# A change to a kernel

A Trainium2 kernel in raw Bass. Each change is traced through the code before it is run; then its result is given, and at the end why.

## The inputs

From the reference program:

~~~python
kernel_name = 'mk_macaron_d1_jaxref_r4_edfe48'
_drawn_inputs = setup_inputs
def setup_inputs(seed: int=0):
    np.random.seed(seed)
    _w = jnp.asarray
    def _L0_attn_setup():
        import jax, jax.numpy as jnp
        import numpy as np
        B, T, D = (2, 512, 256)
        H = 16
        HD = D // H
        WINDOW = 128
        N_GLOBAL = 1
        SCALE = 1.0 / np.sqrt(HD)
        def _attend_mask(T):
            idx = jnp.arange(T)
            dist = jnp.abs(idx[:, None] - idx[None, :])
            attend = dist <= WINDOW
            glb = idx < N_GLOBAL
            attend = attend | glb[:, None] | glb[None, :]
            return attend
        key = jax.random.key(seed)
        ks = jax.random.split(key, 5)
        scale_w = 1.0 / np.sqrt(D)
        return {'x': jax.random.normal(ks[0], (B, T, D), dtype=jnp.float32), 'Wq': jax.random.normal(ks[1], (D, D), dtype=jnp.float32) * scale_w, 'Wk': jax.random.normal(ks[2], (D, D), dtype=jnp.float32) * scale_w, 'Wv': jax.random.normal(ks[3], (D, D), dtype=jnp.float32) * scale_w, 'Wo': jax.random.normal(ks[4], (D, D), dtype=jnp.float32) * scale_w}
    _L0_attn_in = _L0_attn_setup()
    def _L0_ffn_setup():
        import jax, jax.numpy as jnp
        import numpy as np
        CAPACITY_FACTOR = 1.25
        key = jax.random.key(seed)
        ks = jax.random.split(key, 6)
        B, S, H, E = (4, 1024, 256, 8)
        scale = 1.0 / np.sqrt(H)
        return {'tokens': jax.random.normal(ks[0], (B, S, H), dtype=jnp.float32), 'gate_w': jax.random.normal(ks[1], (E, H), dtype=jnp.float32) * scale, 'w1': jax.random.normal(ks[2], (E, H, H), dtype=jnp.float32) * scale, 'b1': jax.random.normal(ks[3], (E, H), dtype=jnp.float32) * 0.01, 'w2': jax.random.normal(ks[4], (E, H, H), dtype=jnp.float32) * scale, 'b2': jax.random.normal(ks[5], (E, H), dtype=jnp.float32) * 0.01}
    _L0_ffn_in = _L0_ffn_setup()
    _d = {'L0_attn_x': _L0_attn_in['x'], 'L0_attn_Wq': _L0_attn_in['Wq'], 'L0_attn_Wk': _L0_attn_in['Wk'], 'L0_attn_Wv': _L0_attn_in['Wv'], 'L0_attn_Wo': _L0_attn_in['Wo'], 'L0_ffn_gate_w': _L0_ffn_in['gate_w'], 'L0_ffn_w1': _L0_ffn_in['w1'], 'L0_ffn_b1': _L0_ffn_in['b1'], 'L0_ffn_w2': _L0_ffn_in['w2'], 'L0_ffn_b2': _L0_ffn_in['b2']}
    _x0 = _d['L0_attn_x']
    _d['L0_attn_x'] = jax.random.normal(jax.random.fold_in(jax.random.key(seed), 1), (4, 2048, 256), dtype=_x0.dtype)
    del _x0
    return _d
def setup_inputs(seed=0):
    import zlib
    import numpy as np
    out = dict(_drawn_inputs(seed))
    spreads = {}
    factors = {}
    for name, (base, spread) in spreads.items():
        noise = np.random.default_rng([zlib.crc32(name.encode()), seed]).standard_normal(out[name].shape)
        drawn = base * np.exp(spread * noise) if base else spread * noise
        out[name] = jnp.asarray(drawn.astype(out[name].dtype))
    for name, factor in factors.items():
        out[name] = (out[name] * factor).astype(out[name].dtype)
    return out
~~~

## The kernel

This version passes the check below. Parts that the changes do not touch are left out, as marked.

~~~python
import concourse.bass as bass
from concourse import mybir
from contextlib import ExitStack
FP32 = mybir.dt.float32
BF16 = mybir.dt.bfloat16
I32 = mybir.dt.int32
ALU = mybir.AluOpType
ACT = mybir.ActivationFunctionType
AX = mybir.AxisListType
B, T, D = 4, 2048, 256
H, HD = 16, 16
E = 8
N = B * T
CAPACITY = int(1.25 * N / E)
EPS = 1e-5
LOGIT_SCALE = 0.25
WINDOW = 128
P = 128
NT = T // P
KC = D // P
HG = 4
NG = H // HG
SP = 32
VW = HD + 1
WIN = 2 * WINDOW + SP
TERMS = 6
KROWS = HD * TERMS
SROWS = KROWS + 3
MASKED = -1.0e30
C_IDENT = 0
C_BAND = C_IDENT + P
C_PICK = C_BAND + 3 * WIN
C_DIAG = C_PICK + NG * SP
C_RANK = C_DIAG + H * VW
C_LOWEST = C_RANK + E
C_END = C_LOWEST + 1
def build(nc, x, wqk, wback, wv, wo, gate, w1, b1, w2, b2, consts, x1, out):
    ctx = ExitStack()
    with ctx:
        def sb(name, shape, dt=FP32):
            return ctx.enter_context(nc.sbuf_tensor(name, shape, dt))
        q_stack = [sb(f"q_stack{i}", [P, HG, T], BF16) for i in range(2)]
        k_stack = [sb(f"k_stack{i}", [P, HG, T + 2 * WINDOW], BF16) for i in range(2)]
# ... lines 44 to 57 left out
        rest = sb("rest", [P, 512])
        wqk_sb = sb("wqk_sb", [P, NG, KC, P])
        wback_sb = sb("wback_sb", [P, NG, D])
        wv_sb = sb("wv_sb", [P, KC, D + HD])
        wo_sb = sb("wo_sb", [P, KC, D + E])
        gate_sb = sb("gate_sb", [P, KC, E])
        con = sb("con", [P, C_END])
        ones = sb("ones", [P, P])
        neg_half = sb("neg_half", [P, 4])
        v0_all = sb("v0_all", [P, H * VW])
        o_raw = sb("o_raw", [P, 4 * P])
        glob_term = sb("glob_term", [P, 4, HG, VW])
        recip = sb("recip", [P, 4, HG])
        s0T = sb("s0T", [P, NT, H])
        row_max = sb("row_max", [P, 2, HG, NT])
# ... lines 73 to 93 left out
        wqk_raw = probs_flat[:, 0:NG * KC * P]
# ... lines 95 to 106 left out
        rank = con[:, C_RANK:C_RANK + E]
        v_heads = v_sb[:, :, :].rearrange("p t (h c) -> p t h c", c=VW)
        v_gates = v_sb[:, :, H * VW:H * VW + E]
        banks = [ctx.enter_context(nc.psum_tensor(f"bank{i}", [P, 512], FP32)) for i in range(8)]
        a_ring, b_ring, o_bank, misc = banks[0:3], banks[3:5], banks[5], banks[6:8]
        names = ["setup_in", "ident_in", "wqk_in", "pick_in", "ones_ready", "wo_in", "half_ready", "x_first0", "x_first1", "x_first2", "x_first3", "x_ring0", "x_ring1", "x_ring2",
                 "wqk_ready", "pads_ready", "k_ones", "v_pads", "wback_in",
                 "stats_ready", "moments_ready", "eps_added", "rstd_ready", "shift_ready", "xn_ready",
                 "base_ready", "logits_in", "move_ready", "moved", "fold_ready",
                 "misc_full0", "misc_full1", "misc_free0", "misc_free1",
                 "peak_ready", "peak0_ready", "sg_ready", "pg_ready", "pg_pads",
                 "row_copied", "row_recip", "row_ready", "first_row", "s0_ready",
                 "piece1_ready", "piece2_ready", "piece3_ready", "rest_ready", "stack0", "stack1", "stack2", "stack3",
# ... lines 120 to 124 left out
        sems = {n: ctx.enter_context(nc.semaphore(n)) for n in names}
        nums = [s.num for s in sems.values()]
        assert max(nums) - min(nums) + 1 == len(nums)
        S = sems
        def reset():
            nc.all_engine_barrier(sems_to_clear=range(min(nums), max(nums) + 1))
        def route(logits, flags):
            L = B * NT
# ... lines 133 to 136 left out
            def wide(r):
                return r.unsqueeze(2).to_broadcast([P, L, E])
# ... lines 139 to 143 left out
                    def step(ins):
                        done[0] += 1
                        ins.then_inc(S["dve_step"], 1)
                        dve.wait_ge(S["dve_step"], done[0])
# ... lines 148 to 154 left out
                    def pick_first_largest(values, selected, a):
                        step(dve.tensor_reduce(row[0], values, AX.X, ALU.max))
                        step(dve.tensor_tensor(a, values, wide(row[0]), ALU.is_equal))
                        step(dve.tensor_tensor(a, a, rank_all, ALU.mult))
                        step(dve.tensor_reduce(row[1], a, AX.X, ALU.max))
                        step(dve.tensor_tensor(selected, rank_all, wide(row[1]), ALU.is_equal))
# ... lines 161 to 175 left out
                def _(act):
                    act.wait_ge(S["dve_step"], 2)
                    act.activation(tmp[1], tmp[0], ACT.Exp).then_inc(S["act_step"], 1)
                @block.tensor
                def _(pe):
                    pe.wait_ge(S["dve_step"], 18)
                    pe.matmul(misc[0][:, 0:E], ones[:, :], chosen, start=True, stop=True)\
                      .then_inc(S["pe_step"], 1)
# ... lines 184 to 187 left out
                def _(sp):
                    load(sp)
                @block.vector
                def _(dve):
                    dve.wait_ge(S["x_ring0"], 16)
                    for t in range(4):
                        dve.bn_stats(stats[:, t, :], x_ring[0][:, t, 0:D]).then_inc(S["stats_ready"], 1)
                    for t in range(4):
                        dve.wait_ge(S["stats_ready"], t + 1)
                        dve.bn_aggr(mean_var[:, 0, t, :], stats[:, t, :]).then_inc(S["moments_ready"], 1)
                    dve.wait_ge(S["rstd_ready"], 1)
                    for t in range(4):
                        dve.tensor_scalar(xn[:, t, :], x_ring[0][:, t, 0:D], mean_var[:, 0, t, 0:1],
                                          rstd[:, 0, t:t + 1], ALU.subtract, ALU.mult)\
                           .then_inc(S["xn_ready"], 1)
                @block.gpsimd
                def _(pool):
                    pool.wait_ge(S["moments_ready"], 4)
                    pool.tensor_scalar(var_eps[:, :], mean_var[:, 0, :, 1], EPS, None, ALU.add)\
                        .then_inc(S["eps_added"], 1)
                    pool.wait_ge(S["eps_added"], 1)
                    pool.tensor_tensor(rstd[:, 0, :], var_eps[:, :], neg_half[:, :], ALU.pow)\
                        .then_inc(S["rstd_ready"], 1)
                @block.tensor
                def _(pe):
                    for p in range(2):
                        pe.wait_ge(S["xn_ready"], 2 * p + 2)
                        for k in range(KC):
                            for t in range(2):
                                last = pe.transpose(misc[p][:, (2 * k + t) * P:(2 * k + t + 1) * P],
                                                    xn[:, 2 * p + t, k * P:(k + 1) * P], ident)
                        last.then_inc(S[f"misc_full{p}"], 1)
                @block.scalar
                def _(act):
                    for p in range(2):
                        act.wait_ge(S[f"misc_full{p}"], 1)
                        act.activation(xnT[:, :, 2 * P * p:2 * P * (p + 1)],
                                       misc[p][:, :].rearrange("p (k n) -> p k n", k=KC), ACT.Copy)
# ... lines 226 to 234 left out
            def chunk_of(dram, c):
                return dram.rearrange("b t d -> (b t) d").rearrange("(c t p) d -> c p t d", t=4, p=P)[
                    bass.ds(c, 1)].rearrange("o p t d -> p (o t) d")
# ... lines 238 to 245 left out
                            def _(sp):
                                for to, frm in ((w1_sb, w1[bass.ds(e, 1)].rearrange("o p k n -> p (o k) n")),
                                                (w2_sb, w2[bass.ds(e, 1)].rearrange("o p k n -> p (o k) n")),
                                                (b1_sb, b1[bass.ds(e, 1)].rearrange("o p k -> p (o k)")),
                                                (b2_sb, b2[bass.ds(e, 1), :])):
                                    sp.dma_start(to, frm).then_inc(S["setup_in"], 16)
# ... lines 252 to 268 left out
                            def _(act):
                                act.wait_ge(S["setup_in"], 64)
                                for f in range(KC):
                                    act.wait_ge(S["pe_step"], f + 1)
                                    act.activation(hT[:, f, :], banks[f][:, :], ACT.Silu,
                                                   bias=b1_sb[:, f:f + 1]).then_inc(S["act_step"], 2)
                            @block.gpsimd
                            def _(pool):
                                pool.tensor_copy(weight, wts[:, bass.ds(c * 4, 4), bass.ds(e, 1)]
                                                 .rearrange("p t o -> p (t o)")).then_inc(S["pool_step"], 1)
                            @block.vector
                            def _(dve):
                                dve.wait_ge(S["pool_step"], 1)
                                for t in range(4):
                                    dve.wait_ge(S["pe_step"], KC + t + 1)
                                    dve.scalar_tensor_tensor(out=x_ring[0][:, t, 0:D], in0=banks[2 + t][:, 0:D],
                                                             scalar=weight[:, t:t + 1], in1=x_ring[0][:, t, 0:D],
                                                             op0=ALU.mult, op1=ALU.add)
# ... lines 287 to 289 left out
                    def _(sp):
                        sp.dma_start(chunk_of(dst, c), x_ring[0][:, :, 0:D]).then_inc(S["stored"], 16)
                        sp.wait_ge(S["stored"], 16)
                reset()
        LAG_B, LAG_PV = NT + 4, NT + 7
        LAG_TURN = LAG_PV + 4
        STACK_DMAS = 2 * TERMS
        MAX_STACKED = 16 * 3
        WARM = 36
        BUSY_XT = ((0, 4), (0, 5), (0, 8), (0, 3))
        BUSY_QK = (3, 4, 0, 0)
        BUSY_A = ((0, 0, 0, 1),)
        Q_TERMS = (0, 0, 1, 1, 0, 2)
        K_TERMS = (0, 1, 1, 0, 2, 0)
        def band_count(n):
            g, j = divmod(n, NT)
            return g * (2 * NT - 2) + min(1 + 2 * j, 2 * NT - 2)
        def pv_count(n, part):
            g, i = divmod(n, NT)
            return g * (3 * NT - 2) + min(3 * i + part, 3 * NT - 2)
        def window(j):
            return (P if j == 0 else 0), (2 * P if j == NT - 1 else 3 * P)
        QK_AT = (-43, -28, -10, 5, 25, 43, 52, 68, 83, 102, 117, 133, 149, 165, 178, 198)
        QK_APART = (2, 2, 2, 2, 2, 2, 1, 3, 1, 1, 1, 1, 1, 1, 2, 2)
        STACK_LAG = 22
        FILLING = 7
        LEFT_AT = {'COPY': 0, 'REST': 1, 'PIECE2': 4, 'PIECE3': 5}
        VALUES_AT = (36, 47, 56, 61, 70, 80, 88, 93)
        VALUES_APART = (2, 1, 1, 2, 2, 1, 1, 0)
        VALUES_AT_OPENING = (36, 47, 56, 61, 71, 80, 88, 94)
        VALUES_APART_OPENING = (1, 1, 1, 2, 2, 1, 1, 0)
        LOGITS_LAG = -2
        FIRST_AT = (-18, -3, 15, 33, 54, 63, 96, 111, 130)
        FIRST_AT_OPENING = (17, 22, 32, 44, 54, 55, 102, 112, 133)
        FIRST_APART = (1, 2, 1, 0, 0, 0, 0, 1, 0)
        EARLY_AT = (-79, -64, -49, -31)
        EARLY = {'LOAD': -20, 'MOMENTS': (1, 3, 5, 7), 'RSTD': 7, 'NORM': (12, 14, 16, 18), 'XT': 19}
        EARLY_AT_OPENING = (-62, -55, -42, -33)
        NORM_LATER = 3
        XT_AT_OPENING = (-40, -31, -24, 6)
        QK_AT_OPENING = (-38, -30, 1, 14, 25, 39, 52, 68, 84, 101, 123, 133, 153, 161, 178, 198)
        OPENING = {'ORDER_HEADS': -55, 'WBACK': -52, 'FOLD': 174, 'K_ONES': 45,
                   'FILL': 20, 'QK_APART': 1, 'STACK': 4, 'STACKS': 12}
        LATE_AT = (99, 115, 131, 146)
        LATE_AT_END = (51, 66, 83, 100)
        LATE = {'LOAD': -6, 'TURN_ATTN': 1, 'PROJECT': ((7, 8, 10, 10), (12, 12, 14, 14)),
                'BASE': 0, 'MOMENTS': (12, 17, 19, 21), 'RSTD': 23, 'STORE': 19}
        OUT_AT = (0, 0, 3, 3, 0, -1, -1, 0, 2, -1, 1, 0, 0, 0, 3, 4)
        OUT = {'TURN': 0, 'ADD': 0, 'RECIP': 1, 'MULT': 1}
        MAX_AT = {'KEY0': -1, 'TURN_MAX': 1, 'MAX': 2, 'PIECES': 3, 'P0': -1, 'EXP0': 6}
        def stages(nb, first):
            opens, begins, ends = {}, {}, {}
            def opening(quarter, *event):
                opens.setdefault(quarter, []).append(event)
            def begin(quarter, *event):
                begins.setdefault(quarter, []).append(event)
            def end(quarter, *event):
                ends.setdefault(quarter, []).append(event)
            BATCH, GROUP = 4 * NT * NG, 4 * NT
# ... lines 349 to 356 left out
            for i, (phase, b, c, at) in enumerate(order):
                plan = EARLY if phase == "EARLY" else LATE
                end(at + plan["LOAD"] if b or phase == "LATE" else -96, "LOAD", i)
                if phase == "LATE":
# ... lines 361 to 368 left out
                    end(at + LATE["BASE"], "BASE", i)
                    end(at + LATE["STORE"], "STORE", i)
                for t in range(4):
                    quarter = plan["MOMENTS"][t]
                    if (phase, b, c) == ("LATE", nb - 1, 3):
                        quarter = LATE["PROJECT"][t // 2][KC * (t % 2) + KC - 1] + 1
                    end(at + quarter, "MOMENTS", i, t)
                end(at + plan["RSTD"], "RSTD", i)
                if phase == "EARLY":
                    for t in range(4):
                        opening(at + EARLY["NORM"][t] + (0 if b else NORM_LATER), "NORM", i, t)
                    turn = at + EARLY["XT"] if b else XT_AT_OPENING[c]
                    for p in range(2):
                        begin(turn, "XT", i, p)
                        opening(turn + 1, "XT_IN", i, p)
            for n in range(NG * nb):
                b, g = divmod(n, NG)
                for c in range(4):
                    at, apart = BATCH * b + QK_AT[4 * g + c], QK_APART[4 * g + c]
# ... lines 388 to 418 left out
            for b in range(nb):
# ... lines 420 to 431 left out
                for stage, at in enumerate(FIRST_AT if b else FIRST_AT_OPENING):
# ... lines 433 to 435 left out
                    at += int(FIRST_APART[stage] * (FIRST_PARTS[stage] - 1)) + 1
                    opening(at, "FIRST_OUT" if stage == 2 else "FIRST_IN", b, stage)
                    if stage == 2:
                        end(at, "FIRST_IN", b, stage)
            end(OPENING["FILL"], "FILL")
            if first:
                end(OPENING["ORDER_HEADS"], "ORDER_HEADS")
                for i in range(2 * HG):
                    end(OPENING["K_ONES"] + 8 * i, "K_ONES", *divmod(i, HG))
                for half in range(2):
                    begin(OPENING["FOLD"] + 16 * half, "FOLD", half)
                    opening(OPENING["FOLD"] + 16 * half + 1, "FOLD_IN", half)
                at = BATCH * nb + 7
                for op in range(ROUTE_OPS):
                    end(at + 4 * op, "ROUTE", op)
                end(max(at + 4 * ROUTE_OPS, BATCH * nb + 4 * LAG_B) + 4, "COUNT")
            return order, opens, begins, ends
        ROUTE_OPS = 19
        ROUTED = B * NT + (B - 1) * NT
        FIRST_PARTS = (4, 4, 4, 1, 1, 1, 1, 4, 1)
        FILLS = ("XT", "TURN_ATTN", "PROJECT", "QK", "TURN_MAX", "TURN", "VALUES", "FIRST", "FOLD")
        PARTED = ("PROJECT", "QK", "VALUES", "FIRST")
        EMPTIED = {"XT_IN": "XT", "TURN_ATTN_IN": "TURN_ATTN", "PROJECT_IN": "PROJECT", "REST": "QK", "QK_COPY": "QK", "PIECES": "TURN_MAX",
# ... lines 459 to 500 left out
        def attend(nb, dram, batch_at, tiles_at, first):
# ... lines 502 to 512 left out
            def bank_of(*key):
                return misc[place[key][0]]
            def filled(*key):
                m, n = place[key]
                return S[f"misc_full{m}"], n + 1
            def emptied(*key):
                m, n = place[key]
                return S[f"misc_free{m}"], n + 1
            def claim(pe, *key):
                m, n = place[key]
                if n:
                    pe.wait_ge(S[f"misc_free{m}"], n)
            def full_sem(*key):
                return S[f"misc_full{place[key][0]}"]
            def free_sem(*key):
                return S[f"misc_free{place[key][0]}"]
            def drained(kind, n):
                if kind == "COPY_OUT":
                    return 4 * n + 3 + LAG_PV > NT * NG * nb
                return order[n][1] == nb - 1
            def x_tiles(i):
                if i in slot_of:
                    return x_ring[slot_of[i][0]][:, :, 0:D]
                return attn[:, 4 * order[i][2]:4 * order[i][2] + 4, :]
            def x_loaded(i):
                if i in slot_of:
                    m, n = slot_of[i]
                    return S[f"x_ring{m}"], 16 * (n + 1)
                return S[f"x_first{order[i][2]}"], 16
            def rows(array, i):
                _, b, c, _ = order[i]
                return array[batch_at(b), 512 * c:512 * (c + 1), :].rearrange("o (t p) d -> p (o t) d", p=P)
            def turned(i):
                _, b, c, _ = order[i]
                return xnT[:, :, 512 * c:512 * (c + 1)]
            def normed(i):
                return S["xn_ready"], 4 * early_count[i + 1]
            def on_vector(i):
                return first and order[i][1] == 0
            def gates(i):
                return x_ring[slot_of[i][0]][:, :, D:D + E]
            def route_view():
                flat = xnT[:, :, :].rearrange("p k n -> p (k n)")
                wide = [flat[:, ROUTED * E * i:ROUTED * E * (i + 1)].rearrange("p (t e) -> p t e", e=E)
                        for i in range(4)]
                rows = [flat[:, ROUTED * (4 * E + i):ROUTED * (4 * E + i + 1)] for i in range(3)]
                return all_logits[:, 0:ROUTED, :], wide, rows
            def stack_sem(x):
                return S[f"stack{x % 4}"]
            def stacked(x):
                return 16 * STACK_DMAS * (x // 4 + 1)
            with nc.Block() as block:
                @block.sync
                def _(sp):
                    if first:
                        sp.dma_start(x_tiles(0), rows(dram, 0)).then_inc(S["x_first0"], 16)
                        sp.dma_start(ident, consts[:, C_IDENT:C_IDENT + P]).then_inc(S["ident_in"], 16)
                        sp.dma_start(wqk_raw, wqk.rearrange("p g k n -> p (g k n)")).then_inc(S["wqk_in"], 16)
                        sp.dma_start(x_tiles(1), rows(dram, 1)).then_inc(S["x_first1"], 16)
                        for dst, src in (
# ... lines 573 to 583 left out
                    for kind, *n in events:
# ... lines 585 to 598 left out
                        elif kind == "WBACK":
# ... lines 600 to 602 left out
                            for half in range(2):
                                sp.dma_start(wback_sb[64 * half:64 * (half + 1), :, :].rearrange("p g d -> p (g d)"),
                                             wback[64 * half:64 * (half + 1), :, :]
                                             .rearrange("(h d) g n -> d h (g n)", h=HG)).then_inc(S["wback_in"], 16)
                        elif kind == "STACK":
                            g, c = n
# ... lines 609 to 613 left out
                            for piece, ready in enumerate(("piece1_ready", "piece2_ready", "piece3_ready")):
                                sp.wait_ge(S[ready], i + 1)
                                for t in range(TERMS):
# ... lines 617 to 620 left out
                                    if K_TERMS[t] == piece and not (first and g == 0 and t):
                                        sp.dma_start(k_stack[g % 2][at, :, k_cols], pieces[i % 2][64:128, piece, :])\
                                          .then_inc(stack_sem(i), 16)
                        elif kind == "MAX":
                            g, = n
                            sp.wait_ge(*emptied("TURN_MAX", g))
                            for i in range(3):
                                sp.dma_start(q_stack[g % 2][KROWS + i:KROWS + i + 1, :, :], neg_max[i][:, :])\
                                  .then_inc(S["max_stacked"], 16)
                        elif kind == "STORE":
                            i, = n
                            for t in range(4):
                                sp.wait_ge(*emptied("PROJECT", i, t))
                            sp.dma_start(rows(out, i), x_tiles(i)).then_inc(store_of[i][0], 16)
                    for m in range(3):
                        laps = [lap for s, lap in store_of.values() if s is S[f"stored{m}"]]
# ... lines 637 to 639 left out
                def _(pe):
                    def keep_busy(count):
                        for _ in range(count):
                            pe.matmul(o_bank[:, 0:P], ones[:, :], ones[:, :], start=True, stop=True)
# ... lines 644 to 647 left out
                    for kind, *n in events:
# ... lines 649 to 708 left out
                        elif kind == "QK":
                            g, c, part = n
                            half, k = divmod(part, KC)
                            if part == 0:
                                if g == 0 and first:
                                    keep_busy(BUSY_QK[c])
                                if g == 0 and c == 0 and first:
                                    pe.wait_ge(S["wqk_ready"], 1)
                                pe.wait_ge(*emptied("XT", early_index[g // NG, c], 1))
                                claim(pe, "QK", g, c)
# ... lines 719 to 740 left out
                        elif kind == "FIRST":
# ... lines 742 to 753 left out
                            elif stage == 1:
                                if part == 0:
                                    pe.wait_ge(*emptied("FIRST", b, 0))
                                    pe.wait_ge(S["wback_in"], 32 * (b + 1))
                                    claim(pe, "FIRST", b, stage)
                                k, half = divmod(part, 2)
# ... lines 760 to 791 left out
                            elif stage == 6:
                                pe.wait_ge(*emptied("VALUES", b, 0))
                                pe.wait_ge(S["v_pads"], 1)
                                claim(pe, "FIRST", b, stage)
                                last = pe.matmul(m[:, 0:H * VW], ones[0:1, :], v_sb[0:1, 0, 0:H * VW],
# ... lines 797 to 814 left out
                        elif kind == "A":
# ... lines 816 to 819 left out
                            if first and n == 0 and h == 0:
                                pe.wait_ge(S["pads_ready"], 1)
                            if h == 0 and t in (0, 3, 7, 11):
                                i = 4 * g + (t + 1) // 4
# ... lines 824 to 844 left out
                        elif kind == "B":
                            n, h = n
                            g, j = divmod(n, NT)
                            c0, c1 = window(j)
                            if j == 0 and h == 0:
                                pe.wait_ge(S["max_stacked"], MAX_STACKED * (g + 1))
                                if first and g < 2:
                                    pe.wait_ge(S["k_ones"], HG * (g + 1))
                            i = HG * n + h
                            if i >= len(b_ring):
                                pe.wait_ge(S["exp_ready"], i - len(b_ring) + 1)
                            for s in range(4):
                                start, final = max(c0, SP * s), min(c1, SP * s + WIN)
                                last = pe.matmul(
                                    b_ring[i % len(b_ring)][SP * s:SP * (s + 1), start:final],
                                    k_stack[g % 2][0:SROWS, h, WINDOW + P * j + SP * s:WINDOW + P * j + SP * (s + 1)],
                                    q_stack[g % 2][0:SROWS, h, P * (j - 1) + start:P * (j - 1) + final],
                                    start=True, stop=True)
                            last.then_inc(S["b_full"], 1)
# ... lines 864 to 900 left out
                def _(act):
                    if first:
                        act.wait_ge(S["half_ready"], 1)
                        act.activation(warm[:, :], neg_half[:, 0:1], ACT.Identity)
                        act.wait_ge(S["pads_ready"], 1)
                    for kind, *n in events:
                        if kind == "NORM" and not on_vector(n[0]):
                            i, t = n
                            if t == 0:
                                act.wait_ge(S["shift_ready"], i + 1)
                                if early_count[i]:
                                    act.wait_ge(*filled("XT", early[early_count[i] - 1], 1))
                            act.activation(xn[:, t, :], x_tiles(i)[:, t, :], ACT.Identity,
                                           bias=shift[:, i % 2, t:t + 1], scale=rstd[:, i % 2, t:t + 1])\
                               .then_inc(S["xn_ready"], 1)
                        elif kind == "ORDER_HEADS":
                            act.wait_ge(S["wqk_in"], 16)
                            act.activation(
                                wqk_sb[:, :, :, :].rearrange("p g k (x d h) -> p (g k x) d h", x=2, h=HG),
                                wqk_raw.rearrange("p (x h d) -> p x d h", h=HG, d=HD), ACT.Copy)\
                               .then_inc(S["wqk_ready"], 1)
                        elif kind == "FOLD_IN":
                            half, = n
                            act.wait_ge(*filled("FOLD", half))
                            if half == 0:
                                act.activation(wo_turned[:, :, :],
                                               bank_of("FOLD", 0)[:, :].rearrange("p (k n) -> p k n", k=KC), ACT.Copy)\
                                   .then_inc(free_sem("FOLD", 0), 1)
                            else:
                                act.activation(gate_sum[:, :], bank_of("FOLD", 1)[:, E * KC:E * (KC + 1)], ACT.Copy)\
                                   .then_inc(S["fold_ready"], 1)
# ... lines 932 to 934 left out
                        elif kind == "XT_IN":
                            i, p = n
                            act.wait_ge(*filled("XT", i, p))
                            act.activation(turned(i)[:, :, 2 * P * p:2 * P * (p + 1)],
                                           bank_of("XT", i, p)[:, :].rearrange("p (k n) -> p k n", k=KC),
                                           ACT.Copy).then_inc(free_sem("XT", i, p), 1)
                        elif kind == "TURN_ATTN_IN" and not drained(kind, n[0]):
                            i, p = n
# ... lines 943 to 946 left out
                            act.activation(attnT[:, p, :, :],
                                           bank_of("TURN_ATTN", i, p)[:, :].rearrange("p (k n) -> p k n", k=KC),
                                           ACT.Copy).then_inc(free_sem("TURN_ATTN", i, p), 1)
                        elif kind == "PIECE1":
                            g, c = n
# ... lines 952 to 980 left out
                        elif kind == "VALUES_IN":
# ... lines 982 to 985 left out
                            act.activation(v_heads[:, t, :, 0:HD],
                                           bank_of("VALUES", b, t)[:, 0:D + HD].rearrange("p (h c) -> p h c", c=HD),
                                           ACT.Copy).then_inc(free_sem("VALUES", b, t), 1)
                        elif kind == "FIRST_OUT":
                            b, stage = n
# ... lines 991 to 993 left out
                        elif kind == "FIRST_IN" and n == [0, 1] and first:
                            m = bank_of("FIRST", 0, 1)
                            act.wait_ge(*filled("FIRST", 0, 1))
                            act.activation(uw[:, :, :], m[:, 0:KC * SP].rearrange("p (k c) -> p k c", k=KC),
                                           ACT.Copy).then_inc(free_sem("FIRST", 0, 1), 1)
                        elif kind == "FIRST_IN" and n == [0, 3] and first:
                            m = bank_of("FIRST", 0, 3)
                            act.wait_ge(*filled("FIRST", 0, 3))
                            turned_rows = m[:, :].rearrange("p (c g e) -> p g c e", c=4, g=4)
                            act.activation(s0T[:, :, :].rearrange("p (g c) h -> p g c h", g=4),
                                           turned_rows[:, :, :, H:2 * H], ACT.Copy).then_inc(S["s0_ready"], 1)
                            act.activation(sg_arg, m[:, :].rearrange("p (m e) -> p m e", m=NT)[:, :, 0:H], ACT.Copy)\
                               .then_inc(free_sem("FIRST", 0, 3), 1)
# ... lines 1007 to 1018 left out
                        elif kind == "B":
                            n, h = n
                            g, j = divmod(n, NT)
                            c0, c1 = window(j)
                            if n >= 4 and h == 0:
                                act.wait_ge(S["pv_done"], pv_count(n - 3, 0))
                            i = HG * n + h
                            act.wait_ge(S["b_full"], i + 1)
                            act.activation(probs[:, j % 4, h, c0:c1], b_ring[i % len(b_ring)][:, c0:c1],
                                           ACT.Exp, scale=LOGIT_SCALE).then_inc(S["exp_ready"], 1)
                        elif kind == "K_ONES":
                            stack, h = n
                            act.activation(k_stack[stack][KROWS:SROWS, h, :].rearrange("p (a b) -> p a b", b=P),
                                           ones[KROWS:SROWS, :].unsqueeze(1)
                                           .to_broadcast([SROWS - KROWS, (T + 2 * WINDOW) // P, P]),
                                           ACT.Copy).then_inc(S["k_ones"], 1)
                        elif kind == "ROUTE" and n[0] == 1:
                            _, wide, _ = route_view()
                            act.wait_ge(S["route_step"], 2)
                            act.activation(wide[1], wide[0], ACT.Exp).then_inc(S["route_exp"], 1)
                        elif kind == "COPY_OUT" and not drained(kind, n[0]):
                            n, = n
                            act.wait_ge(S["pv_done"], pv_count(4 * n + 3, 2))
                            if n:
                                act.wait_ge(*filled("TURN", n - 1))
                            act.activation(o_raw[:, :], o_bank[:, :], ACT.Copy).then_inc(S["o_copied"], 1)
                @block.gpsimd
                def _(pool):
                    for kind, *n in events:
                        if kind == "RSTD":
# ... lines 1049 to 1072 left out
                            else:
# ... lines 1074 to 1083 left out
                                                   ALU.subtract).then_inc(S["moved"], 1)
                                pool.wait_ge(S["moved"], 2 * late + 2)
                                pool.wait_ge(S["rstd_ready"], i + 1)
                                pool.tensor_tensor(logits[1][:, tiles_at(b, c), :], late_move[:, :, :],
                                                   rstd[:, i % 2, :].unsqueeze(2).to_broadcast([P, 4, E]), ALU.mult)\
                                    .then_inc(S["shift_ready"], 1)
                        elif kind == "FILL":
                            pool.memset(v_heads[:, :, 0:H, HD], 1.0).then_inc(S["v_pads"], 1)
                        elif kind == "LOGITS":
                            b, c = n
                            pool.wait_ge(*emptied("VALUES", b, 4 * c + 3))
                            pool.tensor_copy(logits[0][:, tiles_at(b, c), :], v_gates[:, 4 * c:4 * c + 4, :])\
                                .then_inc(S["logits_in"], 1)
# ... lines 1097 to 1153 left out
                        elif kind == "GLOB":
# ... lines 1155 to 1162 left out
                            pool.tensor_tensor(
# ... lines 1164 to 1166 left out
                                p0[:, g % 2, 4 * quartet:4 * quartet + 4, :].unsqueeze(3)
                                .to_broadcast([P, 4, HG, VW]), ALU.mult).then_inc(S["glob_ready"], 1)
                @block.vector
                def _(dve):
                    if first:
                        dve.memset(ones[:, :], 1.0).then_inc(S["ones_ready"], 1)
                        dve.memset(neg_half[:, :], -0.5).then_inc(S["half_ready"], 1)
                        for m in b_ring:
                            dve.memset(m[:, :], 0.0)
                        dve.memset(wv_sb[:, :, D + E:], 0.0)
                        for s in range(2):
                            dve.memset(k_stack[s][0:KROWS, :, 0:WINDOW], 0.0)
                            last = dve.memset(k_stack[s][0:KROWS, :, WINDOW + T:], 0.0)
                        last.then_inc(S["pads_ready"], 1)
                    for kind, *n in events:
                        if kind == "MOMENTS":
                            i, t = n
                            phase, b, c, _ = order[i]
                            if t == 0 and phase == "EARLY":
                                dve.wait_ge(*x_loaded(i))
                            if t == 0 and i >= 2:
# ... lines 1188 to 1247 left out
                            dve.wait_ge(S["compared"], 1)
                            dve.tensor_reduce(small[0:1, 0:1], within[:, :, :].rearrange("p r e -> p (r e)"),
                                              AX.X, ALU.max).then_inc(S["found"], 1)
                            dve.wait_ge(S["found"], 1)
                            dve.tensor_copy(any_kept[:, :], small[0:1, 0:1]).then_inc(S["found"], 1)
                            dve.wait_ge(S["found"], 2)
                        elif kind == "PROJECT_IN":
                            i, t = n
                            if t == 0:
                                dve.wait_ge(*x_loaded(i))
                                dve.wait_ge(S["base_ready"], i - early_count[i] + 1)
                            dve.wait_ge(*filled("PROJECT", i, t))
                            wide = x_ring[slot_of[i][0]][:, t, :]
# ... lines 1261 to 1282 left out
                        elif kind == "FIRST_IN":
# ... lines 1284 to 1325 left out
                            elif stage == 8:
                                dve.tensor_copy(o0_row, m[0:1, 0:H * VW]).then_inc(done, 1)
                                dve.wait_ge(*emptied("FIRST", b, 8))
                                heads = o0_row.rearrange("p (h c) -> p h c", c=VW)
                                dve.reciprocal(small[0:1, 48:48 + H], heads[:, :, HD]).then_inc(S["row_recip"], 1)
                                dve.wait_ge(S["row_recip"], b + 1)
                                dve.tensor_tensor(o0_norm[:, :, :], heads[:, :, 0:HD],
# ... lines 1333 to 1384 left out
                        elif kind == "OUT_RECIP":
                            n, = n
                            dve.wait_ge(S["o_added"], n + 1)
                            sums = bank_of("TURN", n)[:, 0:4 * HG * VW].rearrange("p (t h c) -> p t h c", h=HG, c=VW)
                            dve.reciprocal(recip[:, :, :], sums[:, :, :, HD]).then_inc(S["recip_ready"], 1)
                        elif kind == "OUT_MULT":
                            n, = n
# ... lines 1392 to 1456 left out
def chunked(w):
    return w.reshape(w.shape[0] // P, P, w.shape[1]).transpose(1, 0, 2)
def kernel(**inputs):
# ... lines 1460 to 1479 left out
    for name, array in laid.items():
        arrays[f"in_{name}"] = np.ascontiguousarray(array)
        args[name] = nc.dram_tensor(f"in_{name}", array.shape, FP32, kind="ExternalInput").ap()
    x1 = nc.dram_tensor("x1_scratch", (B, T, D), FP32, kind="Internal").ap()
    out = nc.dram_tensor("out_x", (B, T, D), FP32, kind="ExternalOutput").ap()
# ... lines 1485 to 1488 left out
~~~

## The check

Each version is built for the chip and then run in the instruction-level simulator with its race detector on. The run must end, and the outputs must be finite and agree with the reference within bounds. A version can fail by a data race, a semaphore race, a deadlock, NaN or inf, wrong values, a read of memory that it has not written, or a refusal by the build. The simulator fills memory that was never written with NaN and refuses most reads of bytes that still belong to an earlier tile. The race detector takes semaphore waits and drains, with what follows from them, as order. Queue order serves between TensorE's matmuls and transposes, except in the row-tile case below; on another engine it does not order a compute instruction's write after an earlier compute instruction's read, whatever the distance. It also counts as data races, when nothing orders them, two engines on one PSUM bank and 32-partition quadrant, reads included; two matmuls from different row tiles of one tiling mode into one bank and quadrant; and two Pool instructions in which different Q7 cores both read or both write the same 16 partitions, the cores being counted from each operand's start partition. A wait on an engine's compute instruction covers its earlier compute instructions. Most reads of SBUF or PSUM bytes last written under another tensor's name are refused, padding included.

## Change 1, to the kernel above

~~~diff
--- before.py
+++ after.py
@@ -324,8 +324,7 @@
         FIRST_APART = (1, 2, 1, 0, 0, 0, 0, 1, 0)
         EARLY_AT = (-79, -64, -49, -31)
         EARLY = {'LOAD': -20, 'MOMENTS': (1, 3, 5, 7), 'RSTD': 7, 'NORM': (12, 14, 16, 18), 'XT': 19}
-        EARLY_AT_OPENING = (-62, -55, -42, -33)
-        NORM_LATER = 3
+        EARLY_AT_OPENING = (-62, -52, -44, -35)
         XT_AT_OPENING = (-40, -31, -24, 6)
         QK_AT_OPENING = (-38, -30, 1, 14, 25, 39, 52, 68, 84, 101, 123, 133, 153, 161, 178, 198)
         OPENING = {'ORDER_HEADS': -55, 'WBACK': -52, 'FOLD': 174, 'K_ONES': 45,
@@ -376,7 +375,7 @@
                 end(at + plan["RSTD"], "RSTD", i)
                 if phase == "EARLY":
                     for t in range(4):
-                        opening(at + EARLY["NORM"][t] + (0 if b else NORM_LATER), "NORM", i, t)
+                        opening(at + EARLY["NORM"][t], "NORM", i, t)
                     turn = at + EARLY["XT"] if b else XT_AT_OPENING[c]
                     for p in range(2):
                         begin(turn, "XT", i, p)
@@ -913,12 +912,6 @@
                             act.activation(xn[:, t, :], x_tiles(i)[:, t, :], ACT.Identity,
                                            bias=shift[:, i % 2, t:t + 1], scale=rstd[:, i % 2, t:t + 1])\
                                .then_inc(S["xn_ready"], 1)
-                        elif kind == "ORDER_HEADS":
-                            act.wait_ge(S["wqk_in"], 16)
-                            act.activation(
-                                wqk_sb[:, :, :, :].rearrange("p g k (x d h) -> p (g k x) d h", x=2, h=HG),
-                                wqk_raw.rearrange("p (x h d) -> p x d h", h=HG, d=HD), ACT.Copy)\
-                               .then_inc(S["wqk_ready"], 1)
                         elif kind == "FOLD_IN":
                             half, = n
                             act.wait_ge(*filled("FOLD", half))
@@ -1026,12 +1019,6 @@
                             act.wait_ge(S["b_full"], i + 1)
                             act.activation(probs[:, j % 4, h, c0:c1], b_ring[i % len(b_ring)][:, c0:c1],
                                            ACT.Exp, scale=LOGIT_SCALE).then_inc(S["exp_ready"], 1)
-                        elif kind == "K_ONES":
-                            stack, h = n
-                            act.activation(k_stack[stack][KROWS:SROWS, h, :].rearrange("p (a b) -> p a b", b=P),
-                                           ones[KROWS:SROWS, :].unsqueeze(1)
-                                           .to_broadcast([SROWS - KROWS, (T + 2 * WINDOW) // P, P]),
-                                           ACT.Copy).then_inc(S["k_ones"], 1)
                         elif kind == "ROUTE" and n[0] == 1:
                             _, wide, _ = route_view()
                             act.wait_ge(S["route_step"], 2)
@@ -1087,6 +1074,9 @@
                                 pool.tensor_tensor(logits[1][:, tiles_at(b, c), :], late_move[:, :, :],
                                                    rstd[:, i % 2, :].unsqueeze(2).to_broadcast([P, 4, E]), ALU.mult)\
                                     .then_inc(S["shift_ready"], 1)
+                        elif kind == "K_ONES":
+                            stack, h = n
+                            pool.memset(k_stack[stack][KROWS:SROWS, h, :], 1.0).then_inc(S["k_ones"], 1)
                         elif kind == "FILL":
                             pool.memset(v_heads[:, :, 0:H, HD], 1.0).then_inc(S["v_pads"], 1)
                         elif kind == "LOGITS":
@@ -1251,6 +1241,11 @@
                             dve.wait_ge(S["found"], 1)
                             dve.tensor_copy(any_kept[:, :], small[0:1, 0:1]).then_inc(S["found"], 1)
                             dve.wait_ge(S["found"], 2)
+                        elif kind == "ORDER_HEADS":
+                            dve.wait_ge(S["wqk_in"], 16)
+                            dve.tensor_copy(
+                                wqk_sb[:, :, :, :].rearrange("p g k (x d h) -> p (g k x) d h", x=2, h=HG),
+                                wqk_raw.rearrange("p (x h d) -> p x d h", h=HG, d=HD)).then_inc(S["wqk_ready"], 1)
                         elif kind == "PROJECT_IN":
                             i, t = n
                             if t == 0:
~~~

### Trace

1. The hunks, in order.
- Hunk 1: `EARLY_AT_OPENING` goes from (-62, -55, -42, -33) to (-62, -52, -44, -35) and `NORM_LATER` is removed. This moves MOMENTS, RSTD and NORM of batch 0.
- Hunk 2: NORM of batch 0 loses the +3 offset. It touches `xn`, `xn_ready` and the place of NORM against XT.
- Hunk 3: ORDER_HEADS leaves ScalarE (`wqk_raw` to `wqk_sb`, `wqk_in`, `wqk_ready`).
- Hunk 4: K_ONES leaves ScalarE (`k_stack` partitions 96:99, `ones`, `k_ones`).
- Hunk 5: K_ONES becomes a Pool memset of 1.0 into the same rows.
- Hunk 6: ORDER_HEADS becomes a VectorE `tensor_copy` with the same operands and semaphores.

2. The quarters of batch 0, new against old, with MOMENTS at +(1,3,5,7), RSTD at +7 and NORM at +(12,14,16,18).
- c=0, at -62: MOMENTS -61..-55, RSTD -55. NORM was -47,-45,-43,-41 and is now -50,-48,-46,-44. XT at -40.
- c=1, at -52 (was -55): MOMENTS -51,-49,-47,-45, RSTD -45. NORM -40,-38,-36,-34, unchanged since -55+3 = -52. XT at -31.
- c=2, at -44 (was -42): MOMENTS -43,-41,-39,-37, RSTD -37. NORM was -27,-25,-23,-21 and is now -32,-30,-28,-26. XT at -24.
- c=3, at -35 (was -33): MOMENTS -34..-28, RSTD -28. NORM was -18..-12 and is now -23,-21,-19,-17. XT at 6.
The loads of batch 0 stay at -96 by `end(at + plan["LOAD"] if b or phase == "LATE" else -96, "LOAD", i)`.

3. Does NORM of chunk i overwrite `xn` before the transposes of chunk i-1 have read it? `xn[:, t, :]` is a single buffer of four tiles. The printed ScalarE form guards it at t == 0 with `act.wait_ge(*filled("XT", early[early_count[i] - 1], 1))`. With `first` and batch 0, `on_vector(i)` is true, so NORM runs on VectorE, and that branch is left out.
- Chunk 1: NORM t=0 opens quarter -40, and XT(0) begins in quarter -40, as in the old code.
- Chunk 2: NORM t=0 now opens quarter -32, one quarter before XT(1) begins at -31. It used to come four quarters after.
- Chunk 3: NORM t=0 at -23 follows XT(2) at -24.
Chunk 2 is the only new inversion.

4. Can that inversion close a cycle? The events form one list, but each engine walks it in its own queue, so a VectorE wait at -32 on a TensorE fill at -31 is met if XT(1) needs nothing that VectorE issues after -32.
- XT(1) needs `xn_ready` for chunk 1: `normed(i)` is `4 * early_count[i + 1]` = 8, reached by NORM at -34, which is earlier in VectorE's queue.
- XT(1, p) also runs `claim`, which waits on `misc_free{m}` for the previous tenant of the bank. The fills before it include XT(0, 0) and XT(0, 1) at -40, freed by ScalarE's XT_IN at -39, and QK(0, 0) from -38 with `QK_APART` 1.
- QK is emptied by REST or QK_COPY after the four parts, near -34. This precedes -32 on whichever engine runs it.
- PIECE2 and PIECE3 fall later, but `EMPTIED` does not list them as freeing QK.
- WBACK is a load at -52, FIRST starts at 17 and QK(0, 1) at -30, so no other printed fill lies between.
The placement lines (388 to 418 and 459 to 500) are left out. On the printed offsets there is no cycle, with a margin of one or two quarters.

5. Is the two-slot `mean_var`/`rstd`/`shift` ring (`i % 2`) still respected? MOMENTS(2, 0) at -43 writes slot 0, whose last reader NORM(0, 3) now sits at -44. In the old code these were the end of -41 and the opening of -41. MOMENTS(3, 0) ends quarter -34 and NORM(1, 3) opens quarter -34, so the reader still comes first in the list. The retiming was needed for exactly this order. RSTD(2) at -37 and RSTD(3) at -28 follow the moments they consume.

6. Where ORDER_HEADS lands on VectorE. It ends quarter -55, after MOMENTS(0, 3), and before NORM(0, 0) at -50. It waits `wqk_in` >= 16, and the third DMA of the sync queue, `sp.dma_start(wqk_raw, ...)`, has no wait before it, so VectorE cannot stall for ever. Both operands are fp32 SBUF, start at partition 0 and have three free dims: (g k x) = 16, d = 16, h = 4, which is 1024 elements on each side. Source and destination are different tensors, so the overlap warning for 2-port copies in the Trainium skill, "VectorE: DVE Perf Modes", has nothing to bite on. Neighbouring moments work touches neither `wqk_sb` nor `probs_flat`.

7. Who follows the read of `wqk_raw`? It aliases `probs_flat[:, 0:1024]`, and ScalarE later writes `probs` in B. That write used to be on the reader's engine. The chain now is: VectorE copy increments `wqk_ready`, TensorE waits `wqk_ready` >= 1 at QK(0, 0), TensorE's B matmul increments `b_full`, ScalarE waits `b_full` >= i+1 and writes `probs`. This orders the write after the read. Lines 95 to 106, where other aliases of `probs_flat` could stand, are left out. `wqk_ready` still gets one increment against one wait.

8. Waits that leave with the removed blocks. ScalarE loses `wait_ge(wqk_in, 16)`. No printed ScalarE instruction reads `wqk_raw`, and its later write of `probs` sits behind `b_full`, which follows `wqk_ready`. The removed K_ONES block carried no wait, and its read of `ones` disappears.

9. The Pool memset. Partitions 96:99 start on a quadrant boundary, the tensor is bf16 in SBUF, and each row is 2304 elements, the same bytes as the old 18 × 128. K_ONES runs at 45, 53, ..., 101, for (0,0)..(0,3), (1,0)..(1,3). TensorE waits `k_ones` >= 4 for g=0 and >= 8 for g=1, and the increments come from one engine, so the counts hold. The pad memsets on VectorE cover `0:KROWS` only, and the STACK DMAs fill term rows below 96, so no other printed writer shares rows 96:99.

10. Do two Pool instructions with different Q7 cores write the same 16 partitions? The Trainium skill, "GPSIMD Engine Reference", warns that consecutive Pool instructions are no barrier between cores. Counted from the start partition 96, the memset's partitions 96..98 belong to core 0. Pool's other instructions (FILL at 20, LOGITS, GLOB, RSTD) start at partition 0 and reach 96..111 with core 6. They write `v_sb`, `logits`, `glob_term` and `rstd`, which are other bytes, and no wait stands between them and the memset. The eight memsets all use the same core on disjoint columns. Read as a conflict on shared memory, the rule is not met, since no other printed Pool instruction touches `k_stack`. Read as a conflict on partitions alone, it would be met, and the wording leaves that open.

11. Deadlock through Pool? B of group 0 starts at 4 × `LAG_B` = 80, after K_ONES(0, 3) at 69. Group 1 starts at 144, after 101. So TensorE's wait on `k_ones` points backwards in the list.

12. Weighing. No fault is certain on the printed lines. The possible ones, in order: a stall or `xn` race at NORM(2, 0), one quarter ahead of XT(1), then the Pool core rule on the memset from partition 96. The riskiest new access is the VectorE read of `wqk_raw` against ScalarE's later `probs` write, closed by `pe.wait_ge(S["wqk_ready"], 1)` followed by the `b_full` wait. The version is expected to pass.

Verdict before the run: it passes the check (chance of passing: 66 in 100).

### Result

The version failed with a data race.

~~~text
RaceCondition: Serialization hazard (Pool instruction with Q7 core 6 writing SBUF partitions 96-111 then Pool instruction with Q7 core 0 writing SBUF partitions 96-111): the earlier instruction is Pool instruction #35 and engine Pool is only synchronized with Pool instructions through #34 when the current instruction issues; two Q7 cores both reading, or both writing, the same 16 SBUF partitions at the same time can corrupt data and hang the Pool engine (seen on trn2 hardware). Make the Pool engine wait for the earlier instruction's completion before it issues the current one.
Earlier instruction:
I-23350 :  PL TensorTensor wait:S[piece2_ready]>=5 out=[dt.bfloat16@pieces0_set+1024:[[1536, 128], [1, 512]]] in=[dt.float32@rest_set:[[512, 128], [1, 512]], dt.bfloat16@pieces0_set+512:[[1536, 128], [1, 512]]] op=AluOpType.subtract  update:S[piece3_ready]++1
Current instruction:
I-23351 :  PL Memset out=[dt.bfloat16@k_stack0_set+884736:[[9216, 3], [1, 2304]]] mode=Const constant=16256  update:S[k_ones]++1
~~~

## Trying a fix

Step 10 named this fault but left it open. Its core 6 is Pool instruction #35, the TensorTensor writing `rest` and incrementing `piece3_ready`. Its core 0 is the memset of `k_stack0` at 96. Pool is synchronized only through #34, and the different tensors do not excuse it.

~~~diff
--- before.py
+++ after.py
@@ -1075,7 +1075,4 @@
                                                    rstd[:, i % 2, :].unsqueeze(2).to_broadcast([P, 4, E]), ALU.mult)\
                                     .then_inc(S["shift_ready"], 1)
-                        elif kind == "K_ONES":
-                            stack, h = n
-                            pool.memset(k_stack[stack][KROWS:SROWS, h, :], 1.0).then_inc(S["k_ones"], 1)
                         elif kind == "FILL":
                             pool.memset(v_heads[:, :, 0:H, HD], 1.0).then_inc(S["v_pads"], 1)
@@ -1242,4 +1239,7 @@
                             dve.tensor_copy(any_kept[:, :], small[0:1, 0:1]).then_inc(S["found"], 1)
                             dve.wait_ge(S["found"], 2)
+                        elif kind == "K_ONES":
+                            stack, h = n
+                            dve.memset(k_stack[stack][KROWS:SROWS, h, :], 1.0).then_inc(S["k_ones"], 1)
                         elif kind == "ORDER_HEADS":
                             dve.wait_ge(S["wqk_in"], 16)
~~~

VectorE has no Q7 cores, so the hazard goes for all eight memsets and for the Pool instructions after them, while ScalarE stays relieved. `k_ones` still receives eight increments from one engine. The new risk is VectorE stalling before quarter 69 or 101 on work behind TensorE's waits at 80 and 144, which the offsets make unlikely. A hidden fault around the moved NORM of chunk 2 is the larger doubt. Chance of passing: 86 in 100.

The patched version passed the check.

The run confirms that no Pool pair is refused once the memsets are on VectorE; the patched version was not run on a chip. It cures the fault and keeps ScalarE relieved, but gives up the move to Pool and puts eight memsets in VectorE's queue. The cause's "writing `rest`" is false: the message has `out=[dt.bfloat16@pieces0_set+1024`, and `rest_set` is an input. What VectorE waits for before these memsets stands partly in left-out lines, so that they do not stall it is shown by the run and not by the printed code.

## Why change 1 failed

The check counts two Pool instructions as a race when different Q7 cores both read or both write the same 16 partitions and nothing orders the two. Here the TensorTensor, #35, wrote partitions 96-111 with core 6, and the memset wrote there with core 0 while Pool was synchronized only through #34. The rule speaks of partitions, not bytes, and counts cores from each operand's start partition. In the passing kernel ScalarE wrote these rows, so no such Pool pair arose. The message says corruption and a hang were seen on trn2.

The trace in hindsight. Step 10 had the pair of cores on partitions 96..111, and then let it go: "Read as a conflict on partitions alone, it would be met, and the wording leaves that open." The expected pass rested on the reading that the two writes must share bytes. The check says "both write the same 16 partitions" and names no tensor. Step 12 then ranked this fault second and as only possible, and it named the VectorE read of `wqk_raw` as the riskiest new access, where the Pool memset was the access that failed.

Step 10's "no wait stands between them and the memset" is false for FILL: it comes at quarter 20, before #35, and the message has Pool synchronized through #34. The uncovered instruction was one that step 10 did not list, and its write to `pieces0` lies in lines left out. The printed code still gave reason to suspect such a pair: the K_ONES branch has no wait of its own, and printed Pool writes span all 128 partitions from 0.

The quarters in steps 2, 5 and 11 recount correctly. Step 5's "The retiming was needed for exactly this order" has no support. The other suspicion, NORM(2, 0) one quarter ahead of XT(1), did not come true: the patched version keeps that timing and passed the check.

To carry over. When a compute instruction moves to Pool, count the Q7 cores from each operand's start partition and compare them with the earlier Pool instructions not yet waited for, and do the same for the Pool instructions that follow it. The check refuses two different cores both reading, or both writing, one block of 16 partitions even when the tensors differ; a wait for the earlier instruction's completion orders them.
